# A change to a kernel

A Trainium2 kernel in raw Bass. Each change is traced through the code before it is run; then its result is given, and at the end why.

## The inputs

From the reference program:

~~~python
kernel_name = 'mk_flamingo_gated_d4_seqx_r8_6d53f1'
~~~

The reference program's inputs, by name, type and shape:

~~~text
x: float32 [16, 256, 128]
ctx_1024: float32 [16, 64, 128]
mask_Bx1xSxS2_ik1: int32 [16, 1, 256, 64]
g_xattn: float32 [4]
g_ffn: float32 [4]
L0_xattn_WQ: float32 [16, 128, 64]
L0_xattn_WK: float32 [16, 128, 64]
L0_xattn_WV: float32 [16, 128, 64]
L0_xattn_WO: float32 [1024, 128]
L0_ffn_weight: float32 [128, 128]
L0_ffn_bias: float32 [128]
L0_ffn_delta_w: float32 [128, 4]
L0_ffn_delta_act: float32 [1]
L1_xattn_Wv: float32 [8, 8]
L1_xattn_Wk: float32 [8, 8]
L1_xattn_Wq: float32 [8, 8]
L1_ffn_proj: float32 [128, 16]
L1_ffn_C1: float32 [16, 64]
L1_ffn_Win1: float32 [129, 64]
L1_ffn_Wout1: float32 [512, 64]
L1_ffn_C2: float32 [16, 64]
L1_ffn_Win2: float32 [513, 64]
L1_ffn_Wout2: float32 [128, 64]
L2_xattn_w_sim: float32 [384]
L2_xattn_b_sim: float32 [1]
L2_xattn_W_qv: float32 [512, 128]
L2_xattn_b_qv: float32 [128]
L2_ffn_input_ids: int32 [2, 64]
L2_ffn_gate_w: float32 [16, 128]
L2_ffn_gate_b: float32 [16]
L2_ffn_w13: float32 [16, 128, 128]
L2_ffn_w2: float32 [16, 128, 64]
L2_ffn_w13_s: float32 [128, 128]
L2_ffn_w2_s: float32 [128, 64]
L3_xattn_Wq: float32 [128, 128]
L3_xattn_bq: float32 [128]
L3_xattn_Wk: float32 [128, 128]
L3_xattn_bk: float32 [128]
L3_xattn_Wv: float32 [128, 128]
L3_xattn_bv: float32 [128]
L3_xattn_Wp: float32 [128, 128]
L3_xattn_bp: float32 [128]
L3_ffn_Wg: float32 [128, 8]
L3_ffn_W_in: float32 [8, 128, 512]
L3_ffn_W_out: float32 [8, 256, 128]
~~~

## The kernel

This version passes the check below. Parts that the changes do not touch are left out, as marked.

~~~python
import concourse.bass as bass
from concourse import mybir
from contextlib import ExitStack
class Steps:
    def __init__(self, eng, sem):
        self.eng, self.sem, self.n, self.base = eng, sem, 0, 0
    def __call__(self, ins):
        ins.then_inc(self.sem, 1)
        self.n += 1
        self.eng.wait_ge(self.sem, self.base + self.n)
    def loop(self, start, end, per, body):
        before = self.n
# ... lines 13 to 17 left out
def flamingo_stack(nc, A, out):
    f32, bf16, i32, u32 = mybir.dt.float32, mybir.dt.bfloat16, mybir.dt.int32, mybir.dt.uint32
    ALU, ACT, AX = mybir.AluOpType, mybir.ActivationFunctionType, mybir.AxisListType
    MUL, ADD, SUB, MAX, MIN = ALU.mult, ALU.add, ALU.subtract, ALU.max, ALU.min
    ds = bass.ds
    B, S, D, T = 16, 256, 128, 64
# ... lines 24 to 38 left out
    with ctx:
# ... lines 40 to 56 left out
        xn = sb("xn", [128, 2, TPG, D])
# ... lines 58 to 65 left out
        ident = sb("ident", [128, 128])
# ... lines 67 to 96 left out
        dve_step, pool_step = sem("dve_step"), sem("pool_step")
# ... lines 98 to 113 left out
                self.xn, self.xT, self.xT_evac = sem("n_xn"), sem("n_xT"), sem("n_xT_evac")
# ... lines 115 to 142 left out
        m = type("L2Attention", (), {name: sem(f"m_{name}") for name in (
            "g2", "rb", "rb_evac", "u", "u_evac", "xn", "xT", "xT_evac", "s", "max", "sub", "exp", "normed", "pT", "pT_evac",
# ... lines 145 to 204 left out
        u2, g2, rb = scratch(big_a, 12288, 128, NG, D), scratch(big_a, 14336, 128, B * T), scratch(big_a, 6144, 96, B * T)
        rb3, w2x = big_a[0:96, 15360:15360 + B * T // 2].bitcast(bf16), scratch(big_a, 15872, 128, 3, 32)
# ... lines 207 to 223 left out
        outs3 = nc.dram_tensor("expert_outs", (TOP3 * B * S, D), f32).ap()
# ... lines 225 to 269 left out
        def _(sp):
# ... lines 271 to 276 left out
            for dst, src in ((head_of, "head_of"), (tg, "gates"), (ident, "ident"), (identb, "identb"), (tri, "tri"),
# ... lines 278 to 336 left out
            for n in range(5):
                groups = [g for g in range(NG) if RETURN_OF[g] == n]
                columns = slice(groups[0] * GW, (groups[-1] + 1) * GW)
                for k in range(TOP3):
                    rows_k = outs3[k * B * S:(k + 1) * B * S].rearrange("(p t) d -> p (t d)", p=128)
                    sp.dma_start(yt[:, k, columns], rows_k[:, columns]).then_inc(dma_span[n], 16)
# ... lines 343 to 347 left out
        def _(pe):
# ... lines 349 to 379 left out
            def weights_transpose():
                pe.wait_ge(weights_ready, 2)
                nc.tensor.transpose(bank[6][:, 0:128], wq0[:, :], ident[:, :]).then_inc(kernel0_mm, 1)
            def half_transposes(g, half):
                pe.wait_ge(q_done, 2 * g + 2)
                for j in range(2):
                    mm = nc.tensor.transpose(bank[6][:, j * 128:(j + 1) * 128], xn[:, 1, 2 * half + j], ident[:, :])
# ... lines 387 to 396 left out
            def attention0(s, G):
                def to_features(b):
# ... lines 399 to 405 left out
                    for j in range(2):
                        mm = nc.tensor.transpose(bank[6][:, j * 128:(j + 1) * 128], xn[:, 0, j], ident[:, :])
# ... lines 408 to 440 left out
                def chunk_transposes(j, half):
                    for c in range(4):
                        k = 4 * half + c
                        mm = nc.tensor.transpose(bank[4 + half][:, c * 128:(c + 1) * 128],
                                                 probs[:, j, k * 128:(k + 1) * 128], ident[:, :])
# ... lines 446 to 511 left out
            def narrow_attention(L, s, G, down2=None):
# ... lines 513 to 515 left out
                def to_features(b):
# ... lines 517 to 526 left out
                    for j in range(2):
                        mm = nc.tensor.transpose(dst[:, j * 128:(j + 1) * 128], xn[:, b % 2, j], ident[:, :])
                    if b >= B - AHEAD and not wide:
                        mm = nc.tensor.transpose(dst[:, 3 * 128:4 * 128], ahead[b % 4], ident[:, :])
# ... lines 531 to 612 left out
                def output_tokens(b):
                    pe.wait_ge(s.o_evac, t0 + b + 1)
                    for j in range(2):
                        for c in range(2):
                            dst = bank[7][:, j * S:(j + 1) * S].rearrange("p (i c e) -> p i c e", i=4, c=2)[:, :, c]
                            mm = nc.tensor.transpose(dst, oF[:, c, j * 128:(j + 1) * 128], ident[:, :])
                    mm.then_inc(s.oT, 1)
                def output_features(b):
                    pe.wait_ge(s.y, t0 + b + 1)
                    pe.wait_ge(s.q_evac, min(b + 4, B))
                    for j in range(2):
                        mm = nc.tensor.transpose(bank[6][:, S + j * 128:S + (j + 1) * 128], y[:, j], ident[:, :])
# ... lines 625 to 727 left out
            def similarity_row():
                pe.wait_ge(dma_w[0], len(early) * 16)
                pe.wait_ge(m.g2, 1)
                for n in range(2):
                    nc.tensor.matmul(bank[3 + n][0:96, :], w2x.rearrange("p k e -> p (k e)"), ctxT[:, n * 512:(n + 1) * 512],
                                     start=True, stop=True).then_inc(m.rb, 1)
# ... lines 734 to 742 left out
            def quantised_ffn():
# ... lines 744 to 748 left out
                def attention_features():
                    pe.wait_ge(narrow.xn, 1)
                    for j in range(2):
                        mm = nc.tensor.transpose(bank[6][:, j * 128:(j + 1) * 128], xn[:, 0, j], ident[:, :])
# ... lines 753 to 764 left out
                def transposes(g):
                    pe.wait_ge(q_done, 2 * g + 2)
                    for j in range(TPG):
                        mm = nc.tensor.transpose(bank[0][:, j * 128:(j + 1) * 128], xn[:, 1, j], ident[:, :])
# ... lines 769 to 786 left out
            def mumoe(features_s, similarities):
                def gate_transposes(g):
                    pe.wait_ge(r_a4, g + 1)
                    for j in range(TPG):
                        mm = nc.tensor.transpose(bank[0][:, j * 128:(j + 1) * 128], a4[:, j], ident[:, :])
                    mm.then_inc(r_aT, 1)
                def features(g):
# ... lines 794 to 802 left out
                    for j in range(TPG):
                        src = ahead[j] if g == FA else xn[:, g % 2, j]
                        mm = nc.tensor.transpose(bank[at][:, j * 128:(j + 1) * 128], src, ident[:, :])
# ... lines 806 to 821 left out
                def gates(g, first=False):
# ... lines 823 to 825 left out
                    for k in range(2):
                        rows_k = slice(32 * k, 32 * k + E1)
                        mm = nc.tensor.matmul(bank[1 + k][:, :], cc[rows_k].rearrange("p k r -> p (k r)"), aT[rows_k],
# ... lines 829 to 851 left out
                def turn(g, first=False, second=False, last=False):
# ... lines 853 to 871 left out
                    if last:
                        pe.wait_ge(r_g_evac, 2 * NG - 1)
                        pe.wait_ge(m.g2, 3)
# ... lines 875 to 891 left out
            def similarity_steps():
                def features(g):
                    pe.wait_ge(m.xn, g + 1)
                    for j in range(TPG):
                        mm = nc.tensor.transpose(bank[0][:, j * 128:(j + 1) * 128], xn[:, g % 2, j], ident[:, :])
                    mm.then_inc(m.xT, 1)
                def similarities(g):
# ... lines 899 to 901 left out
                    for j in range(TPG):
                        place, at = 2 * (j % 2) + j // 2, (2 * g + j // 2) * T
                        out_j = bank[1][:, place * T:(place + 1) * T]
                        nc.tensor.matmul(out_j, xnT[:, g % 2, j * 128:(j + 1) * 128], g2[:, at:at + T], start=j == 0, stop=False)
                    of_g = rb3[:, 2 * g * T:2 * (g + 1) * T].unsqueeze(1).broadcast_to([96, 2, 2 * T])
                    nc.tensor.matmul(bank[1][:, 0:TPG * T].rearrange("p (j c) -> p j c", j=2), onesb[0:96, :], of_g,
                                     start=False, stop=True).then_inc(m.s, 1)
                def maxima_transposes(g):
# ... lines 910 to 912 left out
                    for j in range(2):
                        of_j = m1[:, TPG * g + 2 * j:TPG * g + 2 * j + 2]
                        mm = nc.tensor.transpose(bank[6][0:2, j * 128:(j + 1) * 128], of_j, ident[:, :])
                    mm.then_inc(m.mT, 1)
                def weight_transposes(g):
                    pe.wait_ge(m.scaled, g + 1)
                    for j in range(2):
                        mm = nc.tensor.transpose(bank[6][:, 2 * j:2 * j + 2], ew[:, j * 128:(j + 1) * 128], ident[0:2, 0:2])
# ... lines 921 to 928 left out
                def probability_transposes(g):
                    pe.wait_ge(m.normed, g + 1)
                    for j in range(2):
                        mm = nc.tensor.transpose(bank[2][:, j * 128:(j + 1) * 128],
                                                 p4[:, 2 * j:2 * j + 2].rearrange("p k t -> p (k t)"), ident[:, :])
                    mm.then_inc(m.pT, 1)
                def attended(g):
                    pe.wait_ge(m.pT_evac, g + 1)
                    for k in range(2):
                        rows_k = slice(T * k, T * k + T)
                        mm = nc.tensor.matmul(bank[2 + k][:, 0:S], ctxN[rows_k, g], p4T[rows_k, :], start=True, stop=True)
                    mm.then_inc(m.hq, 1)
                def outputs_attended(g):
# ... lines 942 to 944 left out
                    for j in range(2):
                        for k in range(2):
                            rows_k = slice(T * k, T * k + T)
                            nc.tensor.matmul(bank[4 + k][:, j * 128:(j + 1) * 128], p4T[rows_k, j * 128:(j + 1) * 128],
                                             u2[rows_k, g], start=j == 0, stop=False)
# ... lines 950 to 1001 left out
            def layer3_gates():
                nc.tensor.matmul(bank[4][:, 0:NE3], y[:, 0], wg3, start=True, stop=True)
                pe.wait_ge(dma_late, 8 * 16)
                nc.tensor.transpose(bank[4][:, 128:256], wp3, ident[:, :])
# ... lines 1006 to 1011 left out
            def experts2(similarity_turns):
                def features(g):
                    pe.wait_ge(front_sems.xn, F2S["xn"] + g + 1)
# ... lines 1015 to 1018 left out
                    for j in range(TPG):
                        mm = nc.tensor.transpose(bank[7][:, j * 128:(j + 1) * 128], xn[:, g % 2, j], ident[:, :])
# ... lines 1021 to 1028 left out
                def gate_transpose(g):
                    pe.wait_ge(e.routed, g + 1)
                    nc.tensor.transpose(bank[7][0:64, 0:128], comb2.rearrange("p e t -> p (e t)"), ident[:, :]).then_inc(e.cT, 1)
# ... lines 1032 to 1074 left out
            def experts3():
                chunks = CHUNKS3
                def features(q):
# ... lines 1078 to 1081 left out
                    for j in range(n):
                        mm = nc.tensor.transpose(bank[0][:, j * 128:(j + 1) * 128], xs[:, ex, i + j, 0:D], ident[:, :])
# ... lines 1084 to 1136 left out
        def _(act):
# ... lines 1138 to 1317 left out
            def similarity_row():
                for n in range(2):
                    act.wait_ge(m.rb, n + 1)
                    nc.scalar.activation(rb[:, n * 512:(n + 1) * 512], bank[3 + n][0:96, :], ACT.Identity,
                                         bias=colb[0:96, COL_BSIM:COL_BSIM + 1]).then_inc(m.rb_evac, 1)
# ... lines 1323 to 1447 left out
                    act.wait_ge(e.cT, g + 1)
                    if g:
                        act.wait_ge(dma_gates, 16 * g)
                    nc.scalar.copy(cT, bank[7][0:64, 0:128]).then_inc(e.cT_evac, 1)
                features(0)
                scores(0)
                for n in range(NC2 * NG):
                    g, c = divmod(n, NC2)
                    w = 128 if c < NC2 - 1 else F2
                    act.wait_ge(e.h, n + 1)
                    if n > 2:
                        act.wait_ge(e.used, n - 2)
                    nc.scalar.activation(sg[0:w, n % 3], bank[2 * (n % 3)][0:w, :], ACT.Silu).then_inc(e.nonlinear, 1)
                    if n == 0:
                        gate_evac(0)
                    if g + 1 < NG:
                        if c == (4 if g == 0 else 0):
                            features(g + 1)
                        if c == (4 if g == 0 else 2):
                            scores(g + 1)
                        if c == 6:
                            gate_evac(g + 1)
            def experts3():
                chunks = CHUNKS3
                def norms(q):
                    ex, i, n = chunks[q]
                    act.wait_ge(k3.root, LOAD_OF[q])
                    for j in range(i, i + n):
                        ins = nc.scalar.activation(xs[:, ex, j, 0:D], xs[:, ex, j, 0:D], ACT.Identity,
                                                   bias=slot_shift[:, ex, j:j + 1], scale=slot_root[:, ex, j:j + 1])
                    ins.then_inc(k3.normed, 1)
                def features(q):
                    w = chunks[q][2] * 128
                    act.wait_ge(m.xT, T3 + q + 1)
                    if q > 1:
                        act.wait_ge(e.h, e3["h"] + 2 * q - 2)
                    nc.scalar.copy(xsT[:, q % 2, 0:w], bank[0][:, 0:w]).then_inc(m.xT_evac, 1)
                def gelu(u):
                    w = chunks[u // 2][2] * 128
                    act.wait_ge(e.h, e3["h"] + u + 1)
                    if u > 2:
                        act.wait_ge(e.act, e3["act"] + u - 2)
                    nc.scalar.activation(ga[:, u % 3, 0:w], bank[1 + 2 * (u % 3)][:, 0:w], ACT.Gelu).then_inc(e.nonlinear, 1)
                features(0)
                norms(1)
                gelu(0)
                features(1)
                gelu(1)
                norms(2)
                for q in range(1, len(chunks)):
                    if q + 2 < len(chunks):
                        norms(q + 2)
                    if q + 1 < len(chunks):
                        features(q + 1)
                    gelu(2 * q)
                    gelu(2 * q + 1)
                for g in range(NG):
                    act.wait_ge(dma_span[RETURN_OF[g]], 16 + 16 * TOP3)
                    for k in (0, 1) if g in SCALED_GROUPS else (1,):
                        for t in range(TPG * g, TPG * g + TPG):
                            row = yt[:, k, t * D:(t + 1) * D]
                            ins = nc.scalar.activation(row, row, ACT.Copy, scale=gate3[:, k, t:t + 1])
                    ins.then_inc(k3.scaled, 1)
            fold_weights()
            act.wait_ge(dma_const, 26 * 16)
            nc.scalar.activation(tg[:, :], tg[:, :], ACT.Tanh).then_inc(tables_done, 1)
            attention0(att_sems)
            quantised_ffn()
            narrow_attention(1, narrow, D ** -0.5)
            act.wait_ge(layer_done, 3)
            mumoe(lambda: similar_features(0))
            similarity_attention()
            experts2()
            narrow_attention(3, narrow, HD ** -0.5)
            experts3()
        @block.gpsimd
        def _(pool):
            step = Steps(pool, pool_step)
            def spread_keys(G):
                with pool.Fori(0, B) as b:
# ... lines 1528 to 1544 stand in the diff
                    pool.wait_ge(stats_ready, 8)
                for b in range(1 if n == 1 else 0, B):
                    if b > 1:
                        pool.wait_ge(s.xT, t0 + b - 1)
                    elif n == 1:
# ... lines 1550 to 1557 stand in the diff
                        moments_and_roots(slice(first, first + TPG))
                    if n == 1 and b >= B - AHEAD:
                        if b - TPG >= B - AHEAD:
                            pool.wait_ge(s.xT, b - TPG + 1)
                        norm_ahead(b - (B - AHEAD), ahead[b % 4])
                    if 2 * b == SETTLED:
                        pool.wait_ge(stats_ready, (2, 9)[n - 1])
                    for j in range(2):
# ... lines 1566 to 1571 stand in the diff
                        nc.gpsimd.tensor_tensor(tiles, tiles, pbias3[:, :].unsqueeze(1).broadcast_to([128, 2, D]),
                                                ADD).then_inc(biased, 1)
                        if b == 3:
                            row_numbers()
                        if b > 6:
                            to_slots(*divmod(b - 7, 2))
            def similarity_keys():
                step(nc.gpsimd.memset(w2x, 0.0))
                nc.gpsimd.tensor_copy(w2x[:, :, 0:1], colb[:, COL_W2:COL_W2 + 1].unsqueeze(1).broadcast_to([128, 3, 1])) \
                    .then_inc(m.g2, 1)
                nc.gpsimd.tensor_scalar(g2, ctxT[:, :], colb[:, COL_W3:COL_W3 + 1], colb[:, COL_W1:COL_W1 + 1],
                                        MUL, ADD).then_inc(m.g2, 1)
            def moments_and_roots(tiles):
                me, ve, mo, vo = (stats[:, tiles, k] for k in (1, 2, 4, 5))
                apart, spread, square, v = (lnt[:, k, tiles] for k in range(4))
                mu, r, tt, ts = mean[:, tiles], rstd[:, tiles], nc.gpsimd.tensor_tensor, nc.gpsimd.tensor_scalar
                step(tt(apart, me, mo, SUB))
                step(tt(mu, me, mo, ADD))
                step(ts(mu, mu, 0.5, None, MUL))
                step(tt(spread, ve, vo, ADD))
                step(ts(spread, spread, 1.0 / D, LN_EPS, MUL, ADD))
                step(tt(square, apart, apart, MUL))
                step(ts(square, square, 0.25, None, MUL))
                step(tt(v, spread, square, ADD))
                step(ts(r.bitcast(i32), v.bitcast(i32), -0.5, float(0x5f3759df), MUL, ADD))
                for _ in range(3):
                    step(tt(apart, r, r, MUL))
                    step(tt(apart, apart, v, MUL))
                    step(ts(apart, apart, -0.5, 1.5, MUL, ADD))
                    step(tt(r, r, apart, MUL))
            def statistics0(g):
                tiles = slice(TPG * g, TPG * g + TPG)
                shift = lnt[:, 2, tiles]
                pool.wait_ge(att_sems.normed, 4 * g + 5)
                moments_and_roots(tiles)
                step(nc.gpsimd.tensor_tensor(shift, mean[:, tiles], rstd[:, tiles], MUL))
                nc.gpsimd.tensor_scalar(shift, shift, -1.0, None, MUL).then_inc(att_sems.ready, 1)
            def norm_ahead(t, dst):
                return nc.gpsimd.tensor_scalar(dst, x[:, t], mean[:, t:t + 1], rstd[:, t:t + 1], SUB, MUL)
            def unscaled(g):
                pool.wait_ge(q_rounded, 2 * g + 1)
                blocks = unrounded[:, g % 2].rearrange("p j (n k) -> p (j n) k", k=32)
                nc.gpsimd.tensor_tensor(blocks, blocks, qsc[:, g % 2, 2, :].unsqueeze(2).broadcast_to([128, 16, 32]),
                                        MUL).then_inc(q_done, 1)
            def rescaled(g):
                pool.wait_ge(q_rounded, 2 * g + 2)
                blocks = [v.rearrange("p j (n k) -> p (j n) k", k=32) for v in (unrounded[:, g % 2], xn[:, 1])]
                nc.gpsimd.tensor_tensor(blocks[1], blocks[0], qsc[:, g % 2, 1, :].unsqueeze(2).broadcast_to([128, 16, 32]),
                                        MUL).then_inc(q_done, 1)
                tiles = x[:, TPG * g:TPG * g + TPG]
                nc.gpsimd.tensor_tensor(tiles, tiles, bias0.unsqueeze(1).broadcast_to([128, TPG, D]),
                                        ADD).then_inc(biased, 1)
            def attention0(s):
                for b in range(B):
                    if b > 1 and b % 2 == 0:
                        statistics0(b // 2 - 1)
                    if b == 3:
                        pool.wait_ge(dma_w[0], len(early) * 16)
                        pool.wait_ge(tables_done, 1)
                        step(nc.gpsimd.tensor_scalar(bias0, bias0, tg[:, 4:5], None, MUL))
                    if b == B - 1:
                        pool.wait_ge(s.scores, 2 * B)
                        similarity_keys()
                    if b > 2 and b % 2:
                        unscaled((b - 3) // 2)
                    if b > 3 and b % 2 == 0:
                        rescaled(b // 2 - 2)
            def quantised_ffn():
                rescaled(NG - 2)
                pool.wait_ge(att_sems.ready, readied(NG - 1))
                for j in range(2):
                    ins = nc.gpsimd.tensor_scalar(xn[:, 0, j], x[:, j], mean[:, j:j + 1], rstd[:, j:j + 1], SUB, MUL)
                ins.then_inc(narrow.xn, 1)
                unscaled(NG - 1)
                rescaled(NG - 1)
            def mumoe():
                step(nc.gpsimd.memset(a4, 0.0))
                step(nc.gpsimd.memset(scan0, 1.0))
                nc.gpsimd.memset(scan0[:, :, 0:1], 0.0).then_inc(pool_set, 1)
                def norms(g):
                    pool.wait_ge(front_sems.xT, g - FA - 1)
                    for j in range(TPG):
                        t = TPG * g + j
                        ins = nc.gpsimd.tensor_scalar(xn[:, g % 2, j], x[:, t], mean[:, t:t + 1], rstd[:, t:t + 1], SUB, MUL)
                    ins.then_inc(r_xn, 1)
                def squares(q):
# ... lines 1658 to 1660 left out
                    step(nc.gpsimd.tensor_tensor(over, lg[:, tiles], small[:, 4, tiles].unsqueeze(2).broadcast_to(
                        [128, NT // 4, E1]), SUB))
# ... lines 1663 to 1682 left out
            def similarity_norms():
                pool.wait_ge(stats_ready, 4)
                pool.wait_ge(front_sems.xT, NG - FA)
                for g in range(NG):
# ... lines 1687 to 1690 left out
                    for j in range(TPG):
                        t = TPG * g + j
                        ins = nc.gpsimd.tensor_scalar(xn[:, g % 2, j], x[:, t], mean[:, t:t + 1], rstd[:, t:t + 1], SUB, MUL)
                    ins.then_inc(m.xn, 1)
            def norms_and_keys():
                def norms(g):
                    if g > 1:
                        pool.wait_ge(front_sems.xT, F2S["xT"] + g - 1)
                    for j in range(TPG):
                        t = TPG * g + j
                        ins = nc.gpsimd.tensor_scalar(xn[:, g % 2, j], x[:, t], mean[:, t:t + 1], rstd[:, t:t + 1], SUB, MUL)
# ... lines 1702 to 1777 left out
        def _(dve):
# ... lines 1779 to 1801 left out
            def ln_statistics(n):
                me, ve, mo, vo = (stats[:, :, k] for k in (1, 2, 4, 5))
                step(tensor_tensor(lnt[:, 0], me, mo, SUB))
# ... lines 1805 to 1814 left out
            def moments_of(tiles):
                me, ve, mo, vo = (part(stats[:, :, k], tiles) for k in (1, 2, 4, 5))
                step(tensor_tensor(part(lnt[:, 0], tiles), me, mo, SUB))
# ... lines 1818 to 1831 left out
            def norm(dst, t):
                return tensor_scalar(dst, x[:, t], mean[:, ds(t, 1)], rstd[:, ds(t, 1)], SUB, MUL)
# ... lines 1834 to 1853 left out
            def rounded(g):
# ... lines 1855 to 1862 left out
                tensor_tensor(src, src, dst, SUB).then_inc(q_rounded, 1)
# ... lines 1864 to 1868 left out
            def quantise(dst, src, nblk, factor, at=0):
# ... lines 1870 to 1885 left out
                return tensor_tensor(src, src, dst, SUB)
# ... lines 1887 to 1901 left out
            def attention0(s):
# ... lines 1903 to 1908 left out
                def split(b):
# ... lines 1910 to 1912 left out
                    tensor_tensor(parts[:, :, 8:16], both, parts[:, :, 0:8], SUB).then_inc(s.nmax, 1)
# ... lines 1914 to 1920 left out
                def first_statistics(tiles):
                    token_statistics(tiles.start, tiles.stop - tiles.start)
                    step(nc.vector.drain())
# ... lines 1924 to 1953 left out
            def narrow_attention(L, s, last_output):
# ... lines 1955 to 1961 left out
                def split(b):
# ... lines 1963 to 1966 left out
                    tensor_tensor(parts[:, :, 4:8], both, parts[:, :, 0:4], SUB).then_inc(s.split, 1)
# ... lines 1968 to 2035 left out
                def slots(i):
# ... lines 2037 to 2042 left out
                    tensor_tensor(at[:, 1], wide(origin[:, 1]), r[:, 1], SUB)
# ... lines 2044 to 2049 left out
                    nc.vector.drain().then_inc(k3.slots, 1)
                def layer1():
# ... lines 2052 to 2054 left out
                    nc.vector.drain().then_inc(layer_done, 1)
                    values(0)
                    maxima(0, 1)
                    for b in range(B):
# ... lines 2059 to 2061 left out
                        if b == 1:
# ... lines 2063 to 2065 left out
                            nc.vector.drain().then_inc(stats_ready, 1)
# ... lines 2067 to 2074 left out
                        if b == 4:
                            better_root(rest)
                            better_root(rest)
                            nc.vector.drain().then_inc(stats_ready, 1)
# ... lines 2079 to 2088 left out
                def layer3():
# ... lines 2090 to 2095 left out
                    for b in range(B):
# ... lines 2097 to 2114 left out
                        if b == 0:
                            token_statistics(SETTLED, TPG)
                            nc.vector.drain().then_inc(layer_done, 1)
# ... lines 2118 to 2120 left out
                        if b == 2:
# ... lines 2122 to 2124 left out
                            nc.vector.drain().then_inc(stats_ready, 1)
# ... lines 2126 to 2148 left out
            def quantised_ffn():
# ... lines 2150 to 2154 left out
                step(nc.vector.drain())
# ... lines 2156 to 2170 left out
            class Entmax:
# ... lines 2172 to 2181 left out
                def variances(self):
# ... lines 2183 to 2190 left out
                    step(tensor_tensor(dm, me, mo, SUB))
# ... lines 2192 to 2206 left out
                def deltas(self):
                    o, tt, flat = self, tensor_tensor, lambda v: v.rearrange("p t e -> p (t e)")
                    step(tt(o.d, o.zs, o.wide(o.zs[:, :, 0]), SUB))
# ... lines 2210 to 2214 left out
                    step(tt(o.s2, o.wide(o.small[0]), o.s2, SUB))
# ... lines 2216 to 2219 left out
                def thresholds(self):
                    o, sm, reduce, tt = self, self.small, nc.vector.tensor_reduce, tensor_tensor
                    dve.wait_ge(ent_sqrt, o.count)
                    step(tt(o.et1, o.s1, o.et2, SUB))
# ... lines 2224 to 2229 left out
            def mumoe():
# ... lines 2231 to 2272 left out
                for g in range(4, NG):
                    output(g - 1)
                    if g == 5:
                        step(nc.vector.drain())
                        moments_of(settled)
                        first_root(settled)
                    if g == 6:
                        better_root(settled)
                        nc.vector.drain().then_inc(stats_ready, 1)
                        step(tensor_scalar(y[:, 0], ident[:, :], -1.0 / D, None, ADD))
# ... lines 2283 to 2289 left out
            def similarity_attention(last_output):
                first, rest = slice(0, FIRST_NORMED), slice(FIRST_SIMILAR, NT)
                def similarities(g):
# ... lines 2293 to 2297 left out
                    tensor_tensor(p4, sim, peak.unsqueeze(2).broadcast_to([128, TPG, T]), SUB).then_inc(m.sub, 1)
# ... lines 2299 to 2333 left out
                nc.vector.drain().then_inc(layer_done, 1)
                dve.wait_ge(layer_done, 4)
                for g in range(NG):
# ... lines 2337 to 2349 left out
                    if g == 4:
                        step(nc.vector.drain())
# ... lines 2352 to 2362 left out
                    if g == 3:
                        nc.vector.drain().then_inc(stats_ready, 1)
# ... lines 2365 to 2368 left out
                    if g == 6:
                        nc.vector.drain().then_inc(stats_ready, 1)
# ... lines 2371 to 2382 left out
            def experts2(last_output):
# ... lines 2384 to 2428 left out
                for n in range(LAG):
                    used(n)
                    if n == 1:
                        token_statistics(TPG * (NG - 1), TPG)
                        nc.vector.drain().then_inc(layer_done, 1)
# ... lines 2434 to 2439 left out
                for n in range(LAG + 1, NC2 * NG):
# ... lines 2441 to 2454 left out
                    if n == LAG + 6:
                        nc.vector.drain().then_inc(stats_ready, 1)
                    if g and g + 1 < NG and c == 4:
                        route(g + 1)
                    if g == NG - 1 and c == LAG:
                        nc.vector.drain().then_inc(layer_done, 1)
# ... lines 2461 to 2465 left out
                    if g == NG - 1 and c == LAG + 2:
# ... lines 2467 to 2469 left out
                        nc.vector.drain().then_inc(stats_ready, 1)
# ... lines 2471 to 2478 left out
            def gates3():
# ... lines 2480 to 2485 left out
                tensor_tensor(pr[:, :, 0:NE3], lg[:, :, 0:NE3], first.broadcast_to([128, NT, NE3]), SUB)
                tensor_tensor(pr[:, :, NE3:NE3 + TOP3], mx83[:, :, 0:TOP3], first.broadcast_to([128, NT, TOP3]),
                              SUB).then_inc(k3.softmax, 1)
# ... lines 2489 to 2508 left out
            def experts3():
                chunks = CHUNKS3
                def roots(n):
# ... lines 2512 to 2515 left out
                    if n == 0:
                        for j in range(TPG):
                            row = xs[:, 0, j, 0:D]
                            ins = tensor_scalar(row, row, xs[:, 0, j, MEAN:MEAN + 1], slot_root[:, 0, j:j + 1], SUB, MUL)
# ... lines 2520 to 2561 left out
            nc.vector.drain().then_inc(layer_done, 1)
# ... lines 2563 to 2565 left out
            nc.vector.drain().then_inc(layer_done, 1)
            dve.wait_ge(layer_done, 3)
            nc.vector.drain().then_inc(stats_ready, 1)
# ... lines 2569 to 2573 left out
def kernel(**inputs):
# ... lines 2575 to 2581 left out
    arrays = {
        "ident": np.eye(128, dtype=np.float32),
# ... lines 2584 to 2631 left out
~~~

## The check

Each version is built for the chip and then run in the instruction-level simulator with its race detector on. The run must end, and the outputs must be finite and agree with the reference within bounds. A version can fail by a data race, a semaphore race, a deadlock, NaN or inf, wrong values, a read of memory that it has not written, or a refusal by the build. The simulator fills memory that was never written with NaN and refuses most reads of bytes that still belong to an earlier tile.

## Change 1, to the kernel above

~~~diff
--- before.py
+++ after.py
@@ -1528,17 +1528,16 @@
                     nc.gpsimd.tensor_tensor(G[:, ds(b, 1), :].rearrange("p a (h t) -> p (a h) t", h=H // 2),
                                             khat[:, ds(b * T, T)].unsqueeze(1).broadcast_to([128, H // 2, T]),
                                             head8[:, :].unsqueeze(2).broadcast_to([128, H // 2, T]), MUL).then_inc(g_built, 1)
-            def similarity_rows():
-                pool.wait_ge(m.rb_evac, 2)
-                for k in range(3):
-                    rows_k = slice(32 * k, 32 * k + 32)
-                    mid = nc.gpsimd.tensor_scalar(rb[rows_k], rb[rows_k], ident[rows_k, 32 * k:32 * k + 1], None, MUL)
-                    step(mid)
-                    for n in range(k + 1):
-                        step(nc.gpsimd.tensor_copy(rb3[rows_k], rb[rows_k]))
-                        if n < k:
-                            step(nc.gpsimd.tensor_tensor(rb[rows_k], rb[rows_k], rb3[rows_k], SUB))
-                pool.drain().then_inc(m.g2, 1)
+            def similarity_rows(k, n):
+                rows_k = slice(32 * k, 32 * k + 32)
+                if n:
+                    step(nc.gpsimd.tensor_tensor(rb[rows_k], rb[rows_k], rb3[rows_k], SUB))
+                else:
+                    pool.wait_ge(m.rb_evac, 2)
+                    step(nc.gpsimd.tensor_scalar(rb[rows_k], rb[rows_k], ident[rows_k, 32 * k:32 * k + 1], None, MUL))
+                step(nc.gpsimd.tensor_copy(rb3[rows_k], rb[rows_k]))
+                if n == 2:
+                    pool.drain().then_inc(m.g2, 1)
             def attention_norms(n, s):
                 t0 = (n - 1) * B
                 if n == 2:
@@ -1550,8 +1549,6 @@
                         pool.wait_ge(q_xT, turned_to(NG - 1))
                     if n == 1 and 2 * b == 2 * TPG:
                         pool.wait_ge(stats_ready, 1)
-                    if n == 1 and b == 4:
-                        similarity_rows()
                     if n == 1 and b in (B - AHEAD, B - AHEAD + TPG):
                         first = b - (B - AHEAD)
                         pool.wait_ge(s.split, first // 2 + 5)
@@ -1566,6 +1563,9 @@
                         t = 2 * b + j
                         ins = nc.gpsimd.tensor_scalar(xn[:, b % 2, j], x[:, t], mean[:, t:t + 1], rstd[:, t:t + 1], SUB, MUL)
                     ins.then_inc(s.xn, 1)
+                    if n == 1 and 2 <= b < 8:
+                        pool.wait_ge(s.xn, b + 1)
+                        similarity_rows((b - 1) // 2 if b < 5 else 2, (0, 0, 1, 0, 1, 2)[b - 2])
                     if n == 2:
                         pool.wait_ge(s.xn, t0 + b + 1)
                         tiles = x[:, 2 * b:2 * b + 2, :]
~~~

### Trace

1. The diff, hunk by hunk.
 - Hunk 1: `similarity_rows()` becomes `similarity_rows(k, n)`, one piece per call. It touches `rb`, `rb3`, `ident`, `m.rb_evac`, `pool_step` and `m.g2`.
 - Hunk 2: the call before the norms of `b == 4` is removed.
 - Hunk 3: a wait on `s.xn` and one piece are added after the norms of b = 2 to 7, for n == 1 only.
 - No allocation, shape or PSUM bank changes.

2. The indices by hand. The expression is `(b - 1) // 2 if b < 5 else 2`, with n taken from `(0, 0, 1, 0, 1, 2)[b - 2]`.
 - b=2: k=0, n=0.
 - b=3: k=1, n=0.
 - b=4: 3//2=1, n=1.
 - b=5, 6, 7: k=2, n=0, 1, 2.
 The tuple indices run from 0 to 5, so none is out of range. In layer 1 the loop starts at b=1 and runs to 15, so each of the six pieces is issued once.

3. The arithmetic against the old loop.
 - Old k=0: multiply, copy.
 - Old k=1: multiply, copy, subtract, copy.
 - Old k=2: multiply, copy, subtract, copy, subtract, copy.
 - New k=0, n=0: multiply, copy.
 - New k=1: n=0 gives multiply, copy; n=1 gives subtract, copy.
 - New k=2: multiply, copy; subtract, copy; subtract, copy.
 The partition ranges are 0:32, 32:64 and 64:96, and the three rows do not mix. The subtraction reads the `rb3` rows written by the previous piece of the same k, and nothing printed between the pieces writes them. The final bf16 rows hold first part, second part and third part as before.

4. Legality. The operands are `rb[rows_k]`, `rb3[rows_k]` and the column `ident[rows_k, 32 * k:32 * k + 1]`, all in SBUF and starting at partition 32k. The instructions are the same three forms. None has a PSUM operand, which the Trainium skill's PSUM page forbids to GpSimd.

5. Do the Pool instructions order themselves? The Trainium skill's GPSIMD page says consecutive Pool instructions are no barrier between the Q7 cores, so order must come from a wait or an explicit drain. Each piece uses `step(...)`, which increments `pool_step` and waits for the new count before the next instruction. Between pieces stand the xn norms. They write `xn` and increment `s.xn`, not `pool_step`, so they cannot fill the count of a step. The multiply of piece (1,0) touches other rows than piece (0,0), and that piece is complete anyway.

6. The added `pool.wait_ge(s.xn, b + 1)`. `quantised_ffn` increments `narrow.xn` once for b=0, and the loop adds one per b from 1.
 - After b=2 the total is 3, and the wait asks 3.
 - After b=5 it is 6, and the wait asks 6.
 - After b=7 it is 8, and the wait asks 8.
 The increments come from earlier Pool instructions whose inputs are already waited for, so the wait cannot stick. The two tiles of one b have one increment, on j=1. The j=0 norm touches neither `rb` nor `rb3`, so a late finish of it harms nothing here.

7. The increments of `m.g2`. `similarity_keys` gives two at attention0's b=15. The third is the drain, now under `if n == 2`, which only b=7 reaches. PE's `pe.wait_ge(m.g2, 1)` guards the `w2x` product and `pe.wait_ge(m.g2, 3)` stands in `mumoe`. The total is still 3 and all three come from Pool. The drain follows a completed step, and the skill's PSUM page says a drain waits for the engine to go idle, so the count 3 implies finished `rb3` rows. Piece (2,2) is last in program order, so the earlier k are finished too.

8. Can the later end matter to the reader? The PE wait stands in mumoe's `last` turn, and `similarities(g)` reads `rb3` after it. Pool reaches b=7 inside layer 1's norms and needs nothing from mumoe's last turn for that. No cycle appears there.

9. Can the earlier start deadlock? Formerly `pool.wait_ge(m.rb_evac, 2)` stood before the norms of b=4, with xn for b = 0 to 3 issued. Now it stands after the norms of b=2, with xn for b = 0 to 2 issued. It sticks only if the two `m.rb_evac` increments need xn of b=3. PE's `similarity_row` waits on `dma_w[0]` and `m.g2` ≥ 1, neither of which depends on layer 1. ACT's waits on `m.rb`. The call sites of both are in omitted lines, so the place in each queue cannot be fixed. The printed waits give no need of xn(3), but this remains the main uncertainty.

10. The waits at n=2 and n>0. Every call with n>0 skips the `rb_evac` wait. Piece (0,0) has already met it on the same queue, so later calls inherit that order.

11. `rb3` is written from b=2 instead of b=4. It occupies big_a columns 15360 to 15872 on partitions 0:96. `g2` ends at 14336+1024=15360, and `w2x` starts at 15872, so neither overlaps. `rb` occupies 6144 to 7168, clear of `u2` at 12288 to 13312. The neighbours on both sides of `rb3` are written in attention0 after `pool.wait_ge(s.scores, 2 * B)`, much earlier than layer 1's b=2. Could another view of this gap be live until layer 1's b=3? The other aliases of `big_a` are in omitted lines. The printed lines name none.

12. Does a buffer get reused between old and new end? `rb` is now used until b=7. Besides waits and the pieces, the printed Pool work in that span is the norms. The `moments_and_roots` calls start at b = B - AHEAD and write `lnt`, `mean` and `rstd`. AHEAD is not printed; if B - AHEAD fell within 2 to 7, the writes would still be to other tensors and stepped.

13. `ident` reads. Pool waited on `tables_done` in attention0, and ACT increments that after `act.wait_ge(dma_const, 26 * 16)`. The read two trips earlier in layer 1 still lies after that wait.

14. Weighing. Arithmetic, counts and Pool ordering come out the same. The riskiest new access is the earlier `rb` read and `rb3` write at b=2. The first is closed by `pool.wait_ge(m.rb_evac, 2)`, and the `rb3` column range is disjoint from its printed neighbours. What remains is the unprinted place of the `rb_evac` producers, where a hang would be the likeliest failure. The forecast is a pass.

Verdict before the run: it passes the check (chance of passing: 80 in 100).

### Result

The version passed the check. It also gave the right result on a Trainium2 chip.

## Why change 1 passed

A near version failed with a data race:

~~~text
RaceCondition: Serialization hazard (Pool instruction with Q7 core 2 reading SBUF partitions 32-47 then Pool instruction with Q7 core 0 reading SBUF partitions 32-47): the earlier instruction is Pool instruction #238 and engine Pool is only synchronized with Pool instructions through #236 when the current instruction issues; two Q7 cores both reading, or both writing, the same 16 SBUF partitions at the same time can corrupt data and hang the Pool engine (seen on trn2 hardware). Make the Pool engine wait for the earlier instruction's completion before it issues the current one.
Earlier instruction:
[cut]
~~~

From that version to this one:

~~~diff
--- before.py
+++ after.py
@@ -1565,4 +1565,5 @@
                     ins.then_inc(s.xn, 1)
                     if n == 1 and 2 <= b < 8:
+                        pool.wait_ge(s.xn, b + 1)
                         similarity_rows((b - 1) // 2 if b < 5 else 2, (0, 0, 1, 0, 1, 2)[b - 2])
                     if n == 2:
~~~

The place most easily broken is the join between a norm and a piece that starts at partition 32 or 64. The norms `nc.gpsimd.tensor_scalar(xn[:, b % 2, j], ...)` start at partition 0, so core 2 serves partitions 32-47. The piece for k=1 works on `rb[rows_k]` from partition 32, so core 0 serves 32-47. No bytes need be shared. The message states the rule: two Q7 cores both reading, or both writing, the same 16 partitions at once can corrupt data and hang Pool.

The near version differs only by lacking `pool.wait_ge(s.xn, b + 1)`. Its message has core 2, then core 0, reading 32-47, with Pool synchronized through #236 and the earlier instruction #238. The likely pair is the second norm of b=3 and the multiply of piece (1, 0); the message prints no operands.

With the line, `ins.then_inc(s.xn, 1)` on the j=1 norm must complete on all cores first. Each core takes its share in queue order, so the j=0 norm is finished too. After each piece, `step(...)` waits before the next norms go back to the start-0 map. The old block was protected at its entry because k=0 starts at partition 0, and its steps completed before k=1.

The trace in hindsight. The forecast was right, but the real risk was missed. Step 5 decided the Pool order by `pool_step` counts and row overlap, and never compared start partitions. Step 6 is false in "The j=0 norm touches neither `rb` nor `rb3`, so a late finish of it harms nothing here": it reads the partitions of `rows_k` through other cores, and a late finish would be the hazard. It is harmless because the wait on the j=1 norm covers it. Step 6 otherwise asked of the new wait only whether it could stick. Step 14's riskiest access was therefore not the one that nearly failed. Steps 9 and 11 rested on left-out lines; the pass settles the doubts about a hang on `m.rb_evac` and another live view for this build.

To carry over. When Pool instructions on a partition subrange are interleaved with full-height ones, compare the start partitions and require a completion wait or an explicit drain at each change of start, even where the operands share no bytes.
